# Transformer forward pass: attention blocks and routed mixture-of-experts feed-forward layers

A Trainium2 kernel in raw Bass, and a series of changes to it. Each change is traced through the code, then its result is given.

Each block projects queries, keys and values, runs attention over 8 batches of 8 head-pair slots, and then sends the tokens through 8 experts in pairs of 128-row tiles. In `attend` the tensor engine follows the list from `pe_order`: scores go to `sc` for a row maximum on the vector engine, and transposed scores go to `sT`, which the scalar engine exponentiates into four rotating `pT` buffers. The sync engine moves the maxima into `qs` and reloads one of four operand buffers as batches finish. In `experts` every engine except the sync engine walks the same pair index `q`, read from `tables.pairs`, and in the `lagged` mode the down projection of a pair runs behind the gate and up projection of the next. Counting semaphores such as `sT_mm`, `exped`, `timed`, `hl_made` and `y_mm` order all engines.

## The inputs

The reference program's inputs, by name, type and shape:

~~~text
x: float32 [8, 256, 256]
ctx_1024: float32 [8, 256, 256]
L0_xattn_Wq: float32 [256, 256]
L0_xattn_bq: float32 [256]
L0_xattn_Wk: float32 [256, 256]
L0_xattn_bk: float32 [256]
L0_xattn_Wv: float32 [256, 256]
L0_xattn_bv: float32 [256]
L0_xattn_Wo: float32 [256, 256]
L0_xattn_bo: float32 [256]
L0_ffn_router_weight: float32 [8, 256]
L0_ffn_w1: float32 [8, 512, 256]
L0_ffn_w2: float32 [8, 256, 256]
L1_xattn_Wq: float32 [256, 256]
L1_xattn_bq: float32 [256]
L1_xattn_Wk: float32 [256, 256]
L1_xattn_bk: float32 [256]
L1_xattn_Wv: float32 [256, 256]
L1_xattn_bv: float32 [256]
L1_ffn_router_w: float32 [8, 256]
L1_ffn_actor_w1: float32 [50, 256]
L1_ffn_actor_b1: float32 [50]
L1_ffn_actor_w2: float32 [6, 50]
L1_ffn_actor_b2: float32 [6]
L1_ffn_gate_w: float32 [8, 672, 256]
L1_ffn_up_w: float32 [8, 672, 256]
L1_ffn_down_w: float32 [8, 256, 672]
~~~

## The kernel

This version passes the check below. Parts that the changes do not touch are left out, as marked.

~~~python
import concourse.bass as bass
from concourse import mybir
from contextlib import ExitStack
F32 = mybir.dt.float32
F32R = mybir.dt.float32r
BF16 = mybir.dt.bfloat16
I32 = mybir.dt.int32
ALU = mybir.AluOpType
ACT = mybir.ActivationFunctionType
AXX = mybir.AxisListType.X
P = 128
B, S, D = 8, 256, 256
T = B * S
NT = T // P
TB = S // P
FC = D // P
NH, HD = 16, 16
NP = NH // 2
KR = 3 * HD
VW = 32
EPS = 1e-5
SCORE_SCALE = 0.25
GROUPS = 4
STEPS = 7
NBUF = 4
DIRECT = 2
LEAD = 12
class Mem:
    held = []
    def __init__(self, nc, tag):
        self.nc, self.tag, self.stack = nc, tag, ExitStack()
    def __enter__(self):
        return self
    def __exit__(self, *a):
        self.stack.close()
    def sb(self, name, shape, dt=F32):
        return self.stack.enter_context(self.nc.sbuf_tensor(f"{self.tag}_{name}", shape, dt))
    def ps(self, name, shape, dt=F32):
        return self.stack.enter_context(self.nc.psum_tensor(f"{self.tag}_{name}", shape, dt))
    def sem(self, name):
        Mem.held.append(self.nc.alloc_semaphore(f"{self.tag}_{name}"))
        return Mem.held[-1]
# ... lines 43 to 49 left out
class Chain:
    def __init__(self, eng, sem):
        self.eng, self.sem, self.n = eng, sem, 0
    def step(self, ins):
        self.n += 1
        ins.then_inc(self.sem, 1)
    def wait(self):
        self.eng.wait_ge(self.sem, self.n)
def loop(eng, n, body):
    body(0)
    with eng.Fori(1, n) as i:
        body(i)
def wait(eng, sem, value):
    if not (isinstance(value, int) and value <= 0):
        eng.wait_ge(sem, value)
class Norm:
    def __init__(self, m):
# ... lines 67 to 75 left out
    def statistics(self, dve, x_sb, g):
# ... lines 77 to 84 left out
        ve, y, z = self.ve[:, tiles], self.y[:, tiles], self.z[:, tiles]
        dve.tensor_scalar(ve, self.mv[:, tiles, 1], EPS, None, ALU.add).then_inc(self.steps, 1)
        dve.wait_ge(self.rooted, g + 1)
        dve.reciprocal(y, self.root_sb[:, tiles]).then_inc(self.steps, 1)
# ... lines 89 to 137 left out
    def wait(self, eng, b):
        loads = b // NBUF + (b % NBUF >= DIRECT)
        if loads:
            eng.wait_ge(self.q_in[b % NBUF], 96 * loads)
            eng.wait_ge(self.k_in[b % NBUF], 96 * loads)
# ... lines 143 to 151 left out
def project(nc, tag, x_sb, c_sb, ctx_sb, va, ident, his, los, srcs, bqk, bv, operands, first=None, acc=None):
    H = B // 2
    GT = NT // GROUPS
    nw = len(srcs)
    with Mem(nc, tag) as m:
# ... lines 157 to 196 left out
        with nc.Block() as block:
# ... lines 198 to 249 left out
            def _(pool):
                for b in range(B):
                    u, i = b % 2, b // 2
                    if first is not None:
                        pool.wait_ge(c_in[i], 16)
                    wait(pool, v_mm[u], i)
                    c = c_sb[:, :, b * S:(b + 1) * S]
                    pool.tensor_copy(ch[u][:], c).then_inc(ch_ready[u], 1)
                    pool.wait_ge(ch_ready[u], i + 1)
                    pool.tensor_tensor(cl[u][:], c, ch[u][:], ALU.subtract).then_inc(cl_ready[u], 1)
                    if b == 0:
                        if first is not None:
                            identity(pool, ident, zeroed).then_inc(ident_made, 1)
                        pool.memset(ones[:], 1.0).then_inc(ones_made, 1)
# ... lines 264 to 282 left out
                def values(i, u):
                    dve.wait_ge(v_mm[u], i + 1)
                    for t in range(TB):
                        dve.tensor_tensor(
                            va[:, 2 * (2 * i + u) + t, :, 0:HD],
                            pv[u][:, t, :].rearrange("p (h d) -> p h d", h=NH),
                            bvb[:].rearrange("p (h d) -> p h d", h=NH), ALU.add).then_inc(v_ready[u], 1)
# ... lines 290 to 315 left out
            def _(act):
                def high(n, i, u):
                    act.wait_ge(mm_ready[n][u], i + 1)
                    wait(act, stored[n][u], stored_by(i))
                    for j in range(2):
                        act.activation(qkh[n][u][:, j, :], pq[n][u][:, j, :], ACT.Identity,
                                       bias=bqk_sb[:, 2 * n + j:2 * n + j + 1]).then_inc(hi_ready[n][u], 1)
                def split(n):
                    act.wait_ge(w_in[n], 16)
                    act.activation(his[n][:], raws[n], ACT.Copy).then_inc(w_hi, 1)
                def normalise(i, u):
                    wait(act, xt_ready[u], i)
                    for t in range(TB):
                        norm.normalise(act, xn[u][:, t, :], x_sb, TB * (2 * i + u) + t, i).then_inc(xn_ready[u], 1)
                split(0)
                split(1)
                norm.root(act, 0)
                normalise(0, 0)
                split(2)
                act.wait_ge(biases, 32)
                high(1, 0, 0)
                def batches(i, last):
                    for u in range(2):
                        act.wait_ge(xt_ready[u], i + 1)
                        wait(act, mm_ready[0][u], i)
                        act.activation(xh[u][:], pt[u][:], ACT.Copy).then_inc(xh_ready[u], 1)
                        if u == 0 and not last:
                            norm.root(act, i + 1)
                        if not (last and u == 1):
                            normalise(*after(i, u))
                            high(1, *after(i, u))
                        high(0, i, u)
                rounds(batches)
                for n in range(3, nw):
                    split(n)
            @block.tensor
            def _(pe):
                def qk(n, wh, wl, ah, al, i, u):
                    wait(pe, lo_ready[n][u], 2 * i)
                    for j in range(2):
                        last = three_products(
# ... lines 357 to 360 left out
                def of_context(i, u):
                    pe.wait_ge(cl_ready[u], i + 1)
                    qk(1, wkh, wkl, ch[u], cl[u], i, u)
                    if i == 0:
                        pe.wait_ge(w_lo, 2)
                    wait(pe, v_ready[u], 2 * i)
                    for t in range(TB):
                        last = three_products(
# ... lines 369 to 376 left out
                def batches(i, last):
                    for u in range(2):
                        pe.wait_ge(xn_ready[u], 2 * i + 2)
                        wait(pe, xl_ready[u], i)
                        for t in range(TB):
                            for c in range(FC):
# ... lines 383 to 391 left out
def attend(nc, tag, x_sb, ctx_sb, va, ident, operands, bias=None):
    SLOTS = B * NP
    with Mem(nc, tag) as m:
        qs, ks = operands.qs, operands.ks
        pT = [m.sb(f"pT{n}", [P, 2, TB, S]) for n in range(4)]
        mx = [m.sb(f"mx{n}", [P, TB, NH]) for n in range(2)]
        nm = [m.sb(f"nm{n}", [NH, S], F32R) for n in range(2)]
        oT = [m.sb(f"oT{n}", [P, 2, 2 * S]) for n in range(2)]
        rs = m.sb("rs", [P, TB, NH])
        sc = [m.ps(f"sc{n}", [P, TB, S]) for n in range(2)]
        sT = [m.ps(f"sT{n}", [P, 2, 2 * S]) for n in range(2)]
        po = m.ps("po", [P, 2, S])
        pf = m.ps("pf", [P, 512])
        sc_mm, sc_max = m.sem("sc_mm"), m.sem("sc_max")
        mT_mm, nm_made, m_in = m.sem("mT_mm"), m.sem("nm_made"), m.sems("m_in", NBUF)
        sT_mm, exped = m.sem("sT_mm"), m.sem("exped")
        pv_mm, o_out = m.sem("pv_mm"), m.sem("o_out")
# ... lines 409 to 411 left out
        with nc.Block() as block:
            @block.sync
            def _(sp):
                if bias is not None:
                    sp.dma_start(bias_sb[:], bias.partition_broadcast(P)).then_inc(bias_in, 16)
                def maxima(b):
                    n = b % NBUF
                    sp.wait_ge(nm_made, b + 1)
                    for j in range(2):
                        row = 64 * j + KR
                        sp.dma_start(qs[n][row:row + 1, :, :].bitcast(F32), nm[b % 2][NP * j:NP * j + NP, :].bitcast(F32)).then_inc(m_in[n], 16)
                for b in range(DIRECT, NBUF):
                    operands.load(sp, b)
                for b in range(B):
                    maxima(b)
                    if b + 2 in range(NBUF, B):
                        sp.wait_ge(sT_mm, NP * (b + 2 - NBUF + 1))
                        operands.load(sp, b + 2)
            @block.gpsimd
            def _(pool):
                if bias is not None:
                    pool.wait_ge(bias_in, 16)
                for k in range(NT):
                    if bias is None:
                        pool.wait_ge(normed, k + 1)
                    pool.tensor_tensor(x_sb[:, k, :], x_sb[:, k, :],
                                       ctx_sb[:, k, :] if bias is None else bias_sb[:], ALU.add)
            @block.tensor
            def _(pe):
                def scores(n):
                    b, p = divmod(n, NP)
                    if p == 0:
                        operands.wait(pe, b)
                    for j in range(2):
                        rows = slice(64 * j, 64 * j + KR)
                        if n >= 1:
                            pe.wait_ge(sc_max, 2 * (n - 1) + j + 1)
                        for qt in range(TB):
                            last = pe.matmul(sc[j][:, qt, :], qs[b % NBUF][rows, p, qt * P:(qt + 1) * P],
                                             ks[b % NBUF][rows, p, :], start=True, stop=True)
                        last.then_inc(sc_mm, 1)
                def maxima_T(b):
                    pe.wait_ge(sc_max, 2 * NP * (b + 1))
                    for qt in range(TB):
                        last = pe.transpose(pf[0:NH, qt * P:(qt + 1) * P], mx[b % 2][:, qt, :], ident[:])
                    last.then_inc(mT_mm, 1)
                def scores_T(t):
                    b, p = divmod(t, NP)
                    if p == 0:
                        pe.wait_ge(m_in[b % NBUF], 32 * (b // NBUF + 1))
                    if t >= 2:
                        pe.wait_ge(exped, t - 1)
                    for j in range(2):
                        rows = slice(64 * j, 64 * j + KR + 1)
                        for kt in range(TB):
                            last = pe.matmul(sT[t % 2][:, j, kt * S:(kt + 1) * S],
                                             ks[b % NBUF][rows, p, kt * P:(kt + 1) * P],
                                             qs[b % NBUF][rows, p, :], start=True, stop=True)
                    last.then_inc(sT_mm, 1)
                def values(g):
                    b, gb = divmod(g, NP // 2)
                    pe.wait_ge(exped, 2 * g + 2)
                    if g % 2 == 0 and g >= 2:
                        pe.wait_ge(o_out, g // 2)
                    for kt in range(TB):
                        for c in range(4):
                            last = pe.matmul(po[32 * c:32 * c + VW, g % 2, :], va[:, TB * b + kt, 4 * gb + c, :],
                                             pT[(2 * g + c // 2) % 4][:, c % 2, kt, :],
                                             start=(kt == 0), stop=(kt == TB - 1))
                    last.then_inc(pv_mm, 1)
                def outputs_T(b, qt):
                    pe.wait_ge(o_out, 2 * b + 2)
                    for g in range(4):
# ... lines 485 to 488 left out
                for what, k in pe_order(SLOTS):
                    if what in ("mT", "oT"):
                        if shared is not None:
                            pe.wait_ge(nm_made if shared[0] == "mT" else normed, shared[1] + 1)
                        shared = what, k
                    if what == "sT":
                        scores_T(k)
                    elif what == "sc":
                        scores(k)
                    elif what == "mT":
                        maxima_T(k)
                    elif what == "pv":
                        values(k)
                    else:
                        outputs_T(k // TB, k % TB)
            @block.vector
            def _(dve):
                for n in range(SLOTS + LEAD + 6):
                    if n < SLOTS:
                        b, p = divmod(n, NP)
                        for j in range(2):
                            dve.wait_ge(sc_mm, 2 * n + j + 1)
                            if p == 0 and j == 0 and b >= 2:
                                dve.wait_ge(mT_mm, b - 1)
                            dve.tensor_reduce(mx[b % 2][:, :, NP * j + p], sc[j][:], AXX, ALU.max).then_inc(sc_max, 1)
                    if n >= 9 and (n - 9) % NP == 0 and (n - 9) // NP < B:
                        b = (n - 9) // NP
                        dve.wait_ge(mT_mm, b + 1)
                        if b >= 2:
                            dve.wait_ge(m_in[(b - 2) % NBUF], 32 * ((b - 2) // NBUF + 1))
                        dve.tensor_scalar(nm[b % 2][:], pf[0:NH, 0:S], -1.0, None, ALU.mult).then_inc(nm_made, 1)
                    t = n - LEAD
                    for qt in range(TB):
                        if t >= NP + 3 + qt and (t - NP - 3 - qt) % NP == 0 and (t - NP - 3 - qt) // NP < B:
                            k = TB * ((t - NP - 3 - qt) // NP) + qt
                            o = pf[:].rearrange("p (h w) -> p h w", w=VW)
                            dve.wait_ge(oT_mm, k + 1)
                            if k >= 1:
                                dve.wait_ge(normed, k)
                            dve.reciprocal(rs[:, k % 2, :], o[:, :, HD]).then_inc(recip, 1)
                            dve.wait_ge(recip, k + 1)
                            dve.tensor_tensor(ctx_sb[:, k, :].rearrange("p (h d) -> p h d", h=NH), o[:, :, 0:HD],
                                              rs[:, k % 2, :].unsqueeze(2).to_broadcast([P, NH, HD]),
                                              ALU.mult).then_inc(normed, 1)
            @block.scalar
            def _(act):
                for t in range(SLOTS + 2):
                    if t < SLOTS:
                        act.wait_ge(sT_mm, t + 1)
                        if t >= 4:
                            act.wait_ge(pv_mm, (t - 4) // 2 + 1)
                        act.activation(pT[t % 4][:].rearrange("p a b s -> p a (b s)"), sT[t % 2][:], ACT.Exp,
                                       scale=SCORE_SCALE).then_inc(exped, 1)
                    if t >= 5 and (t - 5) % 4 == 0 and (t - 5) // 4 < 2 * B:
                        h = (t - 5) // 4
                        act.wait_ge(pv_mm, 2 * h + 2)
                        if h >= 4 and h % 2 == 0:
                            act.wait_ge(oT_mm, TB * (h // 2 - 1))
                        act.activation(oT[(h // 2) % 2][:, h % 2, :], po[:].rearrange("p g s -> p (g s)"),
                                       ACT.Copy).then_inc(o_out, 1)
def pe_order(slots):
    order = []
    for n in range(slots + LEAD + 6):
        t = n - LEAD
        if 0 <= t < slots:
            order.append(("sT", t))
        if n < slots:
            order.append(("sc", n))
        if n >= 9 and (n - 9) % NP == 0 and (n - 9) // NP < B:
            order.append(("mT", (n - 9) // NP))
        if t >= 3 and (t - 3) % 2 == 0 and (t - 3) // 2 < slots // 2:
            order.append(("pv", (t - 3) // 2))
        for qt in range(TB):
            k = t - NP - 3 - qt
# ... lines 563 to 565 left out
def project_out(nc, tag, x_sb, ctx_sb, ident, w):
    with Mem(nc, tag) as m:
# ... lines 568 to 574 left out
        with nc.Block() as block:
            @block.tensor
            def _(pe):
                for b in range(B + 1):
                    if b < B:
                        u, i = b % 2, b // 2
                        wait(pe, l_ready[u], i)
                        for t in range(TB):
                            for c in range(FC):
                                last = pe.transpose(pt[u][:, c, t * P:(t + 1) * P],
                                                    ctx_sb[:, TB * b + t, c * P:(c + 1) * P], ident[:])
                        last.then_inc(t_mm[u], 1)
                    if b >= 1:
                        u, i = (b - 1) % 2, (b - 1) // 2
                        pe.wait_ge(l_ready[u], i + 1)
                        wait(pe, added[u], i)
                        for t in range(TB):
                            last = three_products(
                                pe, po[u][:, t, :],
                                (lambda c: ch[u][:, c, t * P:(t + 1) * P], lambda c: cl[u][:, c, t * P:(t + 1) * P]),
                                (lambda c: wh[:, c, :], lambda c: wl[:, c, :]), range(FC), True, True)
                        last.then_inc(o_mm[u], 1)
            @block.scalar
            def _(act):
                for b in range(B):
                    u, i = b % 2, b // 2
                    act.wait_ge(t_mm[u], i + 1)
                    wait(act, o_mm[u], i)
                    act.activation(ch[u][:], pt[u][:], ACT.Copy).then_inc(h_ready[u], 1)
            @block.vector
            def _(dve):
                for b in range(B + 1):
                    if b < B:
                        u, i = b % 2, b // 2
                        dve.wait_ge(h_ready[u], i + 1)
                        dve.tensor_tensor(cl[u][:], pt[u][:], ch[u][:], ALU.subtract).then_inc(l_ready[u], 1)
                    if b >= 1:
                        u, i = (b - 1) % 2, (b - 1) // 2
                        dve.wait_ge(o_mm[u], i + 1)
                        x = x_sb[:, TB * (b - 1):TB * b, :]
                        dve.tensor_tensor(x, po[u][:], x, ALU.add).then_inc(added[u], 1)
NE = 8
PAIR = 2 * P
HI = T // P
KINDS = 5
COLS = 2 * NE * (T // PAIR)
PAD_COLS = COLS + HI
AK = 6
I0, I1, A1 = 256, 672, 50
class Tables:
    def __init__(self, m):
        self.gather = m.sb("gather_rows", [P, PAD_COLS], I32)
        self.scatter = m.sb("scatter_rows", [P, PAD_COLS], I32)
        self.weight = m.sb("slot_weight", [P, PAD_COLS])
        self.pairs = m.sb("pairs", [P, 3, NE], I32)
def route(nc, tag, x_sb, ident, tables, weights, rows, acc, router, actor=None):
    A = actor["w1n"] if actor else 0
    R = NE + A
    with Mem(nc, tag) as m:
        norm = Norm(m)
        xn = m.sb("xn", [P, NT, D])
# ... lines 636 to 639 left out
        V = m.sb("value", [P, NT, NE])
        W = m.sb("w", [P, NT, NE])
        M = m.sb("mask", [P, NT, NE])
# ... lines 643 to 694 left out
        with nc.Block() as block:
            @block.sync
            def _(sp):
                sp.dma_start(rw[:], router.rearrange("(c p) n -> p c n", p=P)).then_inc(w_in, 16)
                n_in = 16
                if actor:
                    sp.dma_start(b1[:], actor["b1"].partition_broadcast(P)).then_inc(w_in, 16)
                    sp.dma_start(b2[:], actor["b2"].partition_broadcast(P)).then_inc(w_in, 16)
                    sp.dma_start(w2[:], actor["w2"]).then_inc(w_in, 16)
                    n_in = 64
                weights.load(sp, 0)
                sp.dma_start(acc[0][0:T, :].rearrange("(n p) d -> p n d", p=P), x_sb[:]).then_inc(acc_out, 16)
                sp.dma_start(acc[0][T:T + P, :], x_sb[:, 0, :]).then_inc(acc_out, 16)
                if len(acc) > 1:
                    sp.wait_ge(zeroed, 1)
                    sp.dma_start(acc[1].rearrange("(n p) d -> p n d", p=P),
                                 bc(zeros[:], [P, NT + 1, D])).then_inc(acc_out, 16)
                sp.wait_ge(xn_made, NT)
                sp.dma_start(rows.rearrange("(n p) d -> p n d", p=P), xn[:]).then_inc(rows_out, 16)
                weights.load(sp, 1)
                sp.wait_ge(acc_out, 16 * (1 + len(acc)))
                sp.wait_ge(rows_out, 16)
                sp.wait_ge(w_in, n_in)
            @block.gpsimd
            def _(pool):
                pool.memset(zeros[:], 0.0).then_inc(zeroed, 1)
                pool.memset(tril[:], 0.0).then_inc(consts, 1)
                pool.memset(allone[:], 1.0).then_inc(consts, 1)
                pool.memset(before[:], 0.0).then_inc(consts, 1)
                pool.iota(lanes[:], [[1, P]], base=0, channel_multiplier=0, allow_small_or_imprecise_dtypes=True).then_inc(consts, 1)
                pool.iota(lane1[:], [[0, 1]], base=1, channel_multiplier=1, allow_small_or_imprecise_dtypes=True).then_inc(consts, 1)
                pool.memset(packed[:], 0.0).then_inc(packed_zero, 1)
                pool.iota(spare[:], [[0, 1]], base=T + 1, channel_multiplier=1, allow_small_or_imprecise_dtypes=True).then_inc(consts, 1)
                if actor:
                    pool.iota(number[:], [[1, AK]], base=-AK, channel_multiplier=0, allow_small_or_imprecise_dtypes=True).then_inc(lanes_made, 1)
                pool.wait_ge(consts, 6)
                pool.affine_select(out=tril[:], in_=tril[:], compare_op=ALU.is_ge, fill=1.0, base=0,
                                   pattern=[[-1, P]], channel_multiplier=1).then_inc(consts, 1)
                pool.affine_select(out=before[:], in_=before[:], compare_op=ALU.is_ge, fill=1.0, base=0,
                                   pattern=[[-1, NE], [1, NE]], channel_multiplier=0).then_inc(consts, 1)
                pool.wait_ge(parts_ready, 2)
                for t in range(0, NT, 2):
                    for n in (1, 2):
                        pool.tensor_tensor(kind[:, t:t + 2, :, 2 + n, :], hot_hi[:, t:t + 2],
                                           bc(piece[n][:, t:t + 2].unsqueeze(3), [P, 2, NE, HI]), ALU.mult).then_inc(low_weight_made, 1)
# ... lines 740 to 779 left out
            def _(pe):
                pe.wait_ge(w_in, 64 if actor else 16)
                for t in range(NT + 1):
                    if t < NT:
                        u, i = t % 2, t // 2
                        pe.wait_ge(xn_made, t + 1)
                        wait(pe, xt_out[u], i)
                        for c in range(FC):
                            last = pe.transpose(pt[u][:, c * P:(c + 1) * P], xn[:, t, c * P:(c + 1) * P], ident[:])
                        last.then_inc(t_mm[u], 1)
                    if t >= 1:
                        u, i = (t - 1) % 2, (t - 1) // 2
                        pe.wait_ge(xt_out[u], i + 1)
                        wait(pe, lg_out[u], i)
                        for c in range(FC):
                            last = pe.matmul(pl[u][:, 0:R], xt[u][:, c, :], rw[:, c, :], start=(c == 0), stop=(c == FC - 1))
# ... lines 796 to 810 left out
                pe.matmul(pcount[:, 0, :, :], tril[:], M[:], start=True, stop=True)
                pe.matmul(pcount[:, 1, :, :], allone[:], M[:], start=True, stop=True).then_inc(counted, 1)
                pe.wait_ge(weight_made, 1)
                for t in range(NT):
# ... lines 815 to 824 left out
            def _(dve):
                chain = Chain(dve, step)
                def do(ins):
                    chain.step(ins)
                    chain.wait()
                def pairs_by_expert():
                    do(dve.tensor_scalar(cnt[:], cnt[:], PAIR - 1.0, float(PAIR), ALU.add, ALU.max))
                    do(dve.tensor_copy(tables.pairs[:, 0, :], cnt[:]))
                    do(dve.tensor_scalar(tables.pairs[:, 0, :], tables.pairs[:, 0, :], 8, None, ALU.arith_shift_right))
                    do(dve.tensor_copy(cnt[:], tables.pairs[:, 0, :]))
                    do(dve.tensor_tensor(ahead[:, 0], bc(cnt[:].unsqueeze(1), [P, NE, NE]), before[:], ALU.mult))
                    do(dve.tensor_reduce(rank[:, 0, :], ahead[:, 0], AXX, ALU.add))
                    dve.tensor_copy(tables.pairs[:, 1, :], rank[:, 0, :]).then_inc(paired, 1)
                    do(dve.tensor_tensor(rank[:, 0, :], rank[:, 0, :], cnt[:], ALU.add))
                    do(dve.tensor_scalar(tables.pairs[:, 2, :], rank[:, 0, :], -1.0, None, ALU.add))
                do(dve.memset(ahead[:], 0.0))
                dve.wait_ge(consts, 8)
                do(dve.tensor_copy(lanes16[:], lanes[:]))
                for g in range(GROUPS):
                    norm.statistics(dve, x_sb, g)
                    for t in range(NT)[g * NT // GROUPS:(g + 1) * NT // GROUPS]:
# ... lines 846 to 853 left out
                if actor:
                    dve.wait_ge(w_in, 64)
                    dve.tensor_tensor(ah[:], lg[:, :, NE:R], bc(b1[:].unsqueeze(1), [P, NT, A]), ALU.add).then_inc(a_in, 1)
                dve.wait_ge(from_exp, 1)
                if actor:
# ... lines 859 to 864 left out
                for e in range(NE):
                    for rest_of, op in (((0, e), ALU.is_ge), ((e + 1, NE), ALU.is_gt)):
                        a, b = rest_of
                        if b > a:
                            chain.step(dve.tensor_tensor(ahead[:, :, e, a:b], by[:, :, a:b],
                                                         bc(by[:, :, e:e + 1], [P, NT, b - a]), op))
                chain.wait()
                do(dve.tensor_reduce(rank[:], ahead[:], AXX, ALU.add))
                if actor:
# ... lines 874 to 882 left out
                    do(dve.tensor_scalar(tot[:], tot[:], AK + 1.0, None, ALU.add))
                    dve.tensor_tensor(M[:], rank[:], bc(tot[:].unsqueeze(2), [P, NT, NE]), ALU.is_lt).then_inc(masked, 1)
                    dve.wait_ge(masked, 1)
                    do(dve.tensor_tensor(W[:], V[:], M[:], ALU.mult))
                else:
                    dve.tensor_scalar(M[:], rank[:], 2.0, None, ALU.is_lt).then_inc(masked, 1)
                    dve.wait_ge(masked, 1)
                    do(dve.tensor_tensor(W[:], V[:], M[:], ALU.mult))
# ... lines 891 to 940 left out
class Weights:
    def __init__(self, m, gu, dn, inner, cw):
        self.gu, self.dn, self.inner, self.cw, self.NC = gu, dn, inner, cw, inner // cw
        self.graw = m.sb("graw", [P, FC, 2 * inner])
# ... lines 945 to 948 left out
    def load(self, sp, e):
        if e >= 1:
            sp.wait_ge(self.lo_made, 2 * self.NC * e)
        sp.dma_start(self.graw[:], self.gu[e].rearrange("(c p) n -> p c n", p=P)).then_inc(self.raw_in, 16)
        sp.dma_start(self.draw[:], self.dn[e].rearrange("(c p) n -> p c n", p=self.cw)).then_inc(self.raw_in, 16)
    def slices(self, e, c):
        g = slice(2 * self.cw * c, 2 * self.cw * (c + 1))
        return ((self.graw[:, :, g], self.gh[e % 2][:, :, g], self.gl[e % 2][:, :, g]),
                (self.draw[:, c, :], self.dh[e % 2][:, c, :], self.dl[e % 2][:, c, :]))
    def high(self, act, e, c):
        act.wait_ge(self.raw_in, 32 * (e + 1))
        for raw, hi, lo in self.slices(e, c):
            act.activation(hi, raw, ACT.Copy).then_inc(self.hi_made, 1)
    def low(self, dve, e, c):
        dve.wait_ge(self.hi_made, 2 * (self.NC * e + c + 1))
        for raw, hi, lo in self.slices(e, c):
            dve.tensor_tensor(lo, raw, hi, ALU.subtract).then_inc(self.lo_made, 1)
def experts(nc, tag, ident, tables, rows, acc, weights):
    NC, cw, inner = weights.NC, weights.cw, weights.inner
    gh, gl, dh, dl = weights.gh, weights.gl, weights.dh, weights.dl
    with Mem(nc, tag) as m:
# ... lines 970 to 980 left out
        NG = min(NC, 3)
# ... lines 982 to 989 left out
        def each(eng, body, between=None, opening=None):
            for e in range(NE):
                n = eng.value_load(tables.pairs[0:1, 0, e:e + 1], min_val=1, max_val=T // PAIR)
                first = eng.value_load(tables.pairs[0:1, 1, e:e + 1], min_val=e, max_val=e * (T // PAIR))
                if between:
                    between(e)
                if opening:
                    opening(e, first if e >= 1 else 0)
                    first, n = first + 1, n - 1
                with eng.Fori(0, n) as i:
                    body(e, first + i)
        def last_pair(eng, e):
            return eng.value_load(tables.pairs[0:1, 2, e:e + 1], min_val=e, max_val=COLS // 2)
        with nc.Block() as block:
            @block.sync
            def _(sp):
                for e in range(2, NE):
                    weights.load(sp, e)
                sp.wait_ge(weights.raw_in, 32 * NE)
            @block.gpsimd
            def _(pool):
                def settle(sem, value):
                    pool.wait_ge(sem, value)
                    pool.sem_inc(settled, 1)
                def gather(q, k):
                    pool.tensor_copy(gidx[:], tables.gather[:, bass.ds(2 * q, 2)]).then_inc(index_made, 1)
                    settle(index_made, k)
                    for t in range(2):
                        pool.indirect_dma_start(out=xg[:, t, :], out_offset=None, in_=rows,
                                                in_offset=bass.IndirectOffsetOnAxis(ap=gidx[:, t:t + 1], axis=0)
                                                ).then_inc(gathered, 16)
                def scatter(q, k):
                    settle(y_out, 2 * q + 2)
                    for t in range(2):
                        settle(scattered[t], 16 * q + 16)
                    pool.tensor_copy(sidx[:], tables.scatter[:, bass.ds(2 * q, 2)]).then_inc(index_made, 1)
                    settle(index_made, k)
                    for t in range(2):
                        if t == 1 and len(acc) == 1:
                            settle(scattered[0], 16 * q + 32)
                        pool.indirect_dma_start(out=acc[t % len(acc)], out_offset=bass.IndirectOffsetOnAxis(ap=sidx[:, t:t + 1], axis=0),
                                                in_=ys[:, t, :], in_offset=None, compute_op=ALU.add
                                                ).then_inc(scattered[t], 16)
                def pair(e, q):
                    settle(x_mm, q + 2)
                    if not lagged:
                        gather(q + 2, 2 * q + 3)
                        scatter(q, 2 * q + 4)
                    elif isinstance(q, int):
                        gather(2, 3)
                    else:
                        gather(q + 2, 2 * q + 2)
                        scatter(q - 1, 2 * q + 3)
                for t in range(2):
                    pool.dma_start(sidx[:, t:t + 1], tables.scatter[:, t:t + 1]).then_inc(scattered[t], 16)
                gather(0, 1)
                settle(x_mm, 1)
                gather(1, 2)
                each(pool, pair, opening=pair if lagged else None)
                end = last_pair(pool, NE - 1)
                if lagged:
                    scatter(end, 2 * end + 4)
                for t in range(2):
                    settle(scattered[t], 16 * end + 32)
                settle(gathered, 32 * end + 96)
            @block.tensor
            def _(pe):
                def transposes(q):
                    pe.wait_ge(gathered, 32 * q + 32)
                    for t in range(2):
                        for c in range(FC):
                            last = pe.transpose(px[:, c, t * P:(t + 1) * P], xg[:, t, c * P:(c + 1) * P], ident[:])
                    last.then_inc(x_mm, 1)
                def gate_up(e, q, before=None):
                    n = e % 2
                    pe.wait_ge(xl_made, q + 1)
                    for c in range(NC):
                        if c >= NG:
                            pe.wait_ge(timed, NC * q + c - NG + 1)
                        elif before is not None:
                            pe.wait_ge(timed, NC * before + c + 1)
                        for s in range(2):
                            cols = slice(s * inner + c * cw, s * inner + (c + 1) * cw)
                            last = three_products(pe, pg[c % NG][0:cw, s, :],
                                                  (lambda f: gh[n][:, f, cols], lambda f: gl[n][:, f, cols]),
                                                  (lambda f: xh[:, f, :], lambda f: xl[:, f, :]), range(FC), True, True)
                        last.then_inc(g_mm, 1)
                def down(e, q):
                    n = e % 2
                    for c in range(NC):
                        pe.wait_ge(hl_made, NC * q + c + 1)
                        for t in range(2):
                            cols = slice(t * P, (t + 1) * P)
                            for k, (a, b) in enumerate(((hh, dh[n]), (hl, dh[n]), (hh, dl[n]))):
                                last = pe.matmul(py[:, t, :], a[:, c, cols], b[:, c, :], start=(c == 0 and t == 0 and k == 0),
                                                 stop=(c == NC - 1 and k == 2), skip_group_check=True)
                    last.then_inc(y_mm, 1)
                def pair(e, q):
                    gate_up(e, q, q - 1 if lagged else None)
                    transposes(q + 1)
                    if lagged:
                        down(e, q - 1)
                    else:
                        down(e, q)
                def opening(e, q):
                    before = last_pair(pe, e - 1) if e >= 1 else None
                    gate_up(e, q, before)
                    transposes(q + 1)
                    if e >= 1:
                        down(e - 1, before)
                def between(e):
                    pe.wait_ge(weights.lo_made, 2 * NC * (e + 1))
                transposes(0)
                each(pe, pair, between, opening if lagged else None)
                if lagged:
                    down(NE - 1, last_pair(pe, NE - 1))
            @block.scalar
            def _(act):
                def xhigh(q):
                    act.wait_ge(x_mm, q + 1)
                    act.activation(xh[:], px[:], ACT.Copy).then_inc(xh_made, 1)
                def silu(q, c):
                    act.wait_ge(g_mm, NC * q + c + 1)
                    act.activation(sg[c % 2][:], pg[c % NG][0:cw, 0, :], ACT.Silu).then_inc(silued, 1)
                def high(q, c):
                    act.wait_ge(timed, NC * q + c + 1)
                    act.activation(hh[:, c, :], hf[c % 2][:], ACT.Copy).then_inc(hh_made, 1)
                def opening(e, q):
                    if not lagged and e >= 1:
                        act.wait_ge(y_mm, q)
                    pair(e, q, split=e + 1 < NE)
                def pair(e, q, split=False):
                    if lagged:
                        for c in range(NC):
                            silu(q, c)
                        xhigh(q + 1)
                        wait(act, y_mm, q)
                        for c in range(NC):
                            high(q, c)
                        for c in range(NC if split else 0):
                            weights.high(act, e + 1, c)
                        return
                    for c in range(NC):
                        silu(q, c)
                        if split:
                            weights.high(act, e + 1, c)
                        high(q, c)
                    xhigh(q + 1)
                xhigh(0)
                each(act, pair, opening=opening)
            @block.vector
            def _(dve):
                def xlow(q):
                    dve.wait_ge(xh_made, q + 1)
                    dve.tensor_tensor(xl[:], px[:], xh[:], ALU.subtract).then_inc(xl_made, 1)
                def times(q, c):
                    dve.wait_ge(silued, NC * q + c + 1)
                    dve.tensor_tensor(hf[c % 2][:], pg[c % NG][0:cw, 1, :], sg[c % 2][:], ALU.mult).then_inc(timed, 1)
                def low(q, c):
                    dve.wait_ge(hh_made, NC * q + c + 1)
                    dve.tensor_tensor(hl[:, c, :], hf[c % 2][:], hh[:, c, :], ALU.subtract).then_inc(hl_made, 1)
                def weigh(q):
                    dve.wait_ge(y_mm, q + 1)
                    for t in range(2):
                        dve.wait_ge(scattered[t], 16 * q + 16)
                        dve.tensor_scalar(ys[:, t, :], py[:, t, :], tables.weight[:, bass.ds(2 * q + t, 1)], None,
                                          ALU.mult).then_inc(y_out, 1)
                def opening(e, q):
                    pair(e, q, split=e + 1 < NE)
                def pair(e, q, split=False):
                    if lagged:
                        if not isinstance(q, int):
                            dve.wait_ge(hl_made, NC * q)
                        for c in range(NC):
                            times(q, c)
                        xlow(q + 1)
                        if not isinstance(q, int):
                            weigh(q - 1)
                        for c in range(NC):
                            low(q, c)
                        for c in range(NC if split else 0):
                            weights.low(dve, e + 1, c)
                        return
                    for c in range(NC):
                        times(q, c)
                        if split:
                            weights.low(dve, e + 1, c)
                        low(q, c)
                    xlow(q + 1)
                    weigh(q)
                xlow(0)
                each(dve, pair, opening=opening)
                if lagged:
                    weigh(last_pair(dve, NE - 1))
def moe(nc, tag, x_sb, ident, rows, acc, router, actor, gu, dn, inner, cw):
    with Mem(nc, tag) as m:
        tables = Tables(m)
        weights = Weights(m, gu, dn, inner, cw)
        route(nc, tag + "route", x_sb, ident, tables, weights, rows, acc, router, actor)
        experts(nc, tag + "experts", ident, tables, rows, acc, weights)
def attention(nc, tag, x_sb, c_sb, va, ident, scratch, weights, bqk, bv, bo=None, first=None, acc=None):
    with Mem(nc, tag) as m:
        ctx_sb = m.sb("ctx", [P, NT, D])
# ... lines 1193 to 1200 left out
def build(nc, a, out):
    Mem.held = []
    scratch = [nc.dram_tensor(n, (B, 2, P, S), F32, kind="Internal").ap() for n in ("qh", "ql", "kh", "kl")]
    rows = [nc.dram_tensor(f"rows{n}", (T, D), F32, kind="Internal").ap() for n in range(2)]
    acc = [[nc.dram_tensor(f"acc{t}", (T + P, D), F32, kind="Internal").ap() for t in range(2)], [out]]
# ... lines 1206 to 1236 left out
def kernel(**inputs):
# ... lines 1238 to 1242 left out
    aps = {k: nc.dram_tensor(f"in_{k}", x.shape, mybir.dt.from_np(x.dtype), kind="ExternalInput").ap()
           for k, x in arrays.items()}
    out = nc.dram_tensor("out", (T + P, D), F32, kind="ExternalOutput").ap()
# ... lines 1246 to 1249 left out
~~~

## The check

Each version is built for the chip and then run in the instruction-level simulator with its race detector on. The run must end, and the outputs must be finite and agree with the reference within bounds. A version can fail by a data race (a PSUM bank conflict among them), a semaphore race, a deadlock, NaN or inf, wrong values, a read of memory that it has not written, or a refusal by the build. The simulator fills memory that was never written with NaN and refuses most reads of bytes that still belong to an earlier tile.

## Change 1, to the kernel above

~~~diff
--- before.py
+++ after.py
@@ -626,7 +626,7 @@
         self.gather = m.sb("gather_rows", [P, PAD_COLS], I32)
         self.scatter = m.sb("scatter_rows", [P, PAD_COLS], I32)
         self.weight = m.sb("slot_weight", [P, PAD_COLS])
-        self.pairs = m.sb("pairs", [P, 3, NE], I32)
+        self.pairs = m.sb("pairs", [P, 2, NE], I32)
 def route(nc, tag, x_sb, ident, tables, weights, rows, acc, router, actor=None):
     A = actor["w1n"] if actor else 0
     R = NE + A
@@ -835,8 +835,6 @@
                     do(dve.tensor_tensor(ahead[:, 0], bc(cnt[:].unsqueeze(1), [P, NE, NE]), before[:], ALU.mult))
                     do(dve.tensor_reduce(rank[:, 0, :], ahead[:, 0], AXX, ALU.add))
                     dve.tensor_copy(tables.pairs[:, 1, :], rank[:, 0, :]).then_inc(paired, 1)
-                    do(dve.tensor_tensor(rank[:, 0, :], rank[:, 0, :], cnt[:], ALU.add))
-                    do(dve.tensor_scalar(tables.pairs[:, 2, :], rank[:, 0, :], -1.0, None, ALU.add))
                 do(dve.memset(ahead[:], 0.0))
                 dve.wait_ge(consts, 8)
                 do(dve.tensor_copy(lanes16[:], lanes[:]))
@@ -995,11 +993,11 @@
                     between(e)
                 if opening:
                     opening(e, first if e >= 1 else 0)
-                    first, n = first + 1, n - 1
-                with eng.Fori(0, n) as i:
+                with eng.Fori(1 if opening else 0, n) as i:
                     body(e, first + i)
-        def last_pair(eng, e):
-            return eng.value_load(tables.pairs[0:1, 2, e:e + 1], min_val=e, max_val=COLS // 2)
+        def pairs_in_all(eng):
+            return eng.value_load(tables.pairs[0:1, 1, NE - 1:NE], min_val=NE - 1, max_val=COLS // 2) \
+                + eng.value_load(tables.pairs[0:1, 0, NE - 1:NE], min_val=1, max_val=T // PAIR)
         with nc.Block() as block:
             @block.sync
             def _(sp):
@@ -1046,12 +1044,12 @@
                 settle(x_mm, 1)
                 gather(1, 2)
                 each(pool, pair, opening=pair if lagged else None)
-                end = last_pair(pool, NE - 1)
+                total = pairs_in_all(pool)
                 if lagged:
-                    scatter(end, 2 * end + 4)
+                    scatter(total - 1, 2 * total + 2)
                 for t in range(2):
-                    settle(scattered[t], 16 * end + 32)
-                settle(gathered, 32 * end + 96)
+                    settle(scattered[t], 16 * total + 16)
+                settle(gathered, 32 * total + 64)
             @block.tensor
             def _(pe):
                 def transposes(q):
@@ -1060,14 +1058,12 @@
                         for c in range(FC):
                             last = pe.transpose(px[:, c, t * P:(t + 1) * P], xg[:, t, c * P:(c + 1) * P], ident[:])
                     last.then_inc(x_mm, 1)
-                def gate_up(e, q, before=None):
+                def gate_up(e, q):
                     n = e % 2
                     pe.wait_ge(xl_made, q + 1)
                     for c in range(NC):
-                        if c >= NG:
+                        if c >= NG or (lagged and not isinstance(q, int)):
                             pe.wait_ge(timed, NC * q + c - NG + 1)
-                        elif before is not None:
-                            pe.wait_ge(timed, NC * before + c + 1)
                         for s in range(2):
                             cols = slice(s * inner + c * cw, s * inner + (c + 1) * cw)
                             last = three_products(pe, pg[c % NG][0:cw, s, :],
@@ -1085,24 +1081,23 @@
                                                  stop=(c == NC - 1 and k == 2), skip_group_check=True)
                     last.then_inc(y_mm, 1)
                 def pair(e, q):
-                    gate_up(e, q, q - 1 if lagged else None)
+                    gate_up(e, q)
                     transposes(q + 1)
                     if lagged:
                         down(e, q - 1)
                     else:
                         down(e, q)
                 def opening(e, q):
-                    before = last_pair(pe, e - 1) if e >= 1 else None
-                    gate_up(e, q, before)
+                    gate_up(e, q)
                     transposes(q + 1)
                     if e >= 1:
-                        down(e - 1, before)
+                        down(e - 1, q - 1)
                 def between(e):
                     pe.wait_ge(weights.lo_made, 2 * NC * (e + 1))
                 transposes(0)
                 each(pe, pair, between, opening if lagged else None)
                 if lagged:
-                    down(NE - 1, last_pair(pe, NE - 1))
+                    down(NE - 1, pairs_in_all(pe) - 1)
             @block.scalar
             def _(act):
                 def xhigh(q):
@@ -1158,8 +1153,6 @@
                     pair(e, q, split=e + 1 < NE)
                 def pair(e, q, split=False):
                     if lagged:
-                        if not isinstance(q, int):
-                            dve.wait_ge(hl_made, NC * q)
                         for c in range(NC):
                             times(q, c)
                         xlow(q + 1)
@@ -1180,7 +1173,7 @@
                 xlow(0)
                 each(dve, pair, opening=opening)
                 if lagged:
-                    weigh(last_pair(dve, NE - 1))
+                    weigh(pairs_in_all(dve) - 1)
 def moe(nc, tag, x_sb, ident, rows, acc, router, actor, gu, dn, inner, cw):
     with Mem(nc, tag) as m:
         tables = Tables(m)
~~~

The change drops row 2 of `tables.pairs`, derives the last pair from `first` and `pairs_in_all`, starts the loops at 1 after an `opening`, and removes the `hl_made` wait before `times`. Two things are to be checked: whether `q - 1` and `pairs_in_all` minus one name the pair that `last_pair` named, and whether `times` overwrites `hf` only after `high` and `low` have read the previous pair.

Row 0 of `tables.pairs` holds each expert's pair count and row 1 the pairs ahead of it. For `e >= 1` the `q` of `opening` is row 1 of `e`, which is row 1 plus row 0 of `e - 1`, so `q - 1` is that expert's last pair. `pairs_in_all` adds both rows of expert 7, so `total - 1` equals the old `end`, and `2 * total + 2` equals `2 * end + 4`.

In lagged mode DVE runs pair 0 as every `times`, `xlow(1)`, then every `low`. On the first `Fori` trip of expert 0, `times(1, 0)` overwrites `hf[0]`, which `low(0, 0)` reads. It waits on `silued`, which follows `g_mm`. `gate_up` there waited for `xl_made` 2 and `timed`, raised by `xlow(1)` and `times`, both ahead of `low(0, 0)`. `hl_made` reports `low`, and PE waits for it in `down`, after that `gate_up`.

No semaphore orders the read before the write. The Trainium skill's page "VectorE: DVE Perf Modes" reports stale data for same-engine reads behind writes, not for this case; the rule broken is the race detector's.

Verdict: it fails with a data race.

Result: the version failed with a data race.

~~~text
RaceCondition: Single-core race (core 0)
WRITE(m0experts_hf0) without proper synchronization with prior op READ(m0experts_hf0) which is DVE instruction #581, but this WRITE is only synchronized with DVE instructions through #580.
Prior Instruction I-7070 : DVE TensorTensor wait:S[m0experts_hh_made]>=1 out=[dt.float32r@m0experts_hl_set:[[512, 128], [1, 256]]] in=[dt.float32@m0experts_hf0_set:[[256, 128], [1, 256]], dt.float32r@m0experts_hh_set:[[512, 128], [1, 256]]] op=AluOpType.subtract  update:S[m0experts_hl_made]++1
Current Instruction I-7089 : DVE TensorTensor wait:S[m0experts_silued]>=R[DVE_tmp_7086] out=[dt.float32@m0experts_hf0_set:[[256, 128], [1, 256]]] in=[dt.float32@m0experts_pg0_set+256:[[512, 128], [1, 256]], dt.float32@m0experts_sg0_set:[[256, 128], [1, 256]]] op=AluOpType.mult  update:S[m0experts_timed]++1
~~~

## Change 2, to the kernel above

~~~diff
--- before.py
+++ after.py
@@ -24,6 +24,7 @@
 STEPS = 7
 NBUF = 4
 DIRECT = 2
+BANKS = 3
 LEAD = 12
 class Mem:
     held = []
@@ -398,8 +399,8 @@
         nm = [m.sb(f"nm{n}", [NH, S], F32R) for n in range(2)]
         oT = [m.sb(f"oT{n}", [P, 2, 2 * S]) for n in range(2)]
         rs = m.sb("rs", [P, TB, NH])
-        sc = [m.ps(f"sc{n}", [P, TB, S]) for n in range(2)]
-        sT = [m.ps(f"sT{n}", [P, 2, 2 * S]) for n in range(2)]
+        sc = [m.ps(f"sc{n}", [P, TB, S]) for n in range(BANKS)]
+        sT = [m.ps(f"sT{n}", [P, TB * S]) for n in range(BANKS)]
         po = m.ps("po", [P, 2, S])
         pf = m.ps("pf", [P, 512])
         sc_mm, sc_max = m.sem("sc_mm"), m.sem("sc_max")
@@ -438,39 +439,39 @@
                                        ctx_sb[:, k, :] if bias is None else bias_sb[:], ALU.add)
             @block.tensor
             def _(pe):
-                def scores(n):
+                def scores(n, j):
                     b, p = divmod(n, NP)
-                    if p == 0:
+                    if p == 0 and j == 0:
                         operands.wait(pe, b)
-                    for j in range(2):
-                        rows = slice(64 * j, 64 * j + KR)
-                        if n >= 1:
-                            pe.wait_ge(sc_max, 2 * (n - 1) + j + 1)
-                        for qt in range(TB):
-                            last = pe.matmul(sc[j][:, qt, :], qs[b % NBUF][rows, p, qt * P:(qt + 1) * P],
-                                             ks[b % NBUF][rows, p, :], start=True, stop=True)
-                        last.then_inc(sc_mm, 1)
+                    rows = slice(64 * j, 64 * j + KR)
+                    h = 2 * n + j
+                    if h >= BANKS:
+                        pe.wait_ge(sc_max, h - BANKS + 1)
+                    for qt in range(TB):
+                        last = pe.matmul(sc[h % BANKS][:, qt, :], qs[b % NBUF][rows, p, qt * P:(qt + 1) * P],
+                                         ks[b % NBUF][rows, p, :], start=True, stop=True)
+                    last.then_inc(sc_mm, 1)
                 def maxima_T(b):
                     pe.wait_ge(sc_max, 2 * NP * (b + 1))
                     for qt in range(TB):
                         last = pe.transpose(pf[0:NH, qt * P:(qt + 1) * P], mx[b % 2][:, qt, :], ident[:])
                     last.then_inc(mT_mm, 1)
-                def scores_T(t):
+                def scores_T(t, j):
                     b, p = divmod(t, NP)
-                    if p == 0:
+                    if p == 0 and j == 0:
                         pe.wait_ge(m_in[b % NBUF], 32 * (b // NBUF + 1))
-                    if t >= 2:
-                        pe.wait_ge(exped, t - 1)
-                    for j in range(2):
-                        rows = slice(64 * j, 64 * j + KR + 1)
-                        for kt in range(TB):
-                            last = pe.matmul(sT[t % 2][:, j, kt * S:(kt + 1) * S],
-                                             ks[b % NBUF][rows, p, kt * P:(kt + 1) * P],
-                                             qs[b % NBUF][rows, p, :], start=True, stop=True)
+                    h = 2 * t + j
+                    if h >= BANKS:
+                        pe.wait_ge(exped, h - BANKS + 1)
+                    rows = slice(64 * j, 64 * j + KR + 1)
+                    for kt in range(TB):
+                        last = pe.matmul(sT[h % BANKS][:, kt * S:(kt + 1) * S],
+                                         ks[b % NBUF][rows, p, kt * P:(kt + 1) * P],
+                                         qs[b % NBUF][rows, p, :], start=True, stop=True)
                     last.then_inc(sT_mm, 1)
                 def values(g):
                     b, gb = divmod(g, NP // 2)
-                    pe.wait_ge(exped, 2 * g + 2)
+                    pe.wait_ge(exped, 4 * g + 4)
                     if g % 2 == 0 and g >= 2:
                         pe.wait_ge(o_out, g // 2)
                     for kt in range(TB):
@@ -492,9 +493,9 @@
                             pe.wait_ge(nm_made if shared[0] == "mT" else normed, shared[1] + 1)
                         shared = what, k
                     if what == "sT":
-                        scores_T(k)
+                        scores_T(k // 2, k % 2)
                     elif what == "sc":
-                        scores(k)
+                        scores(k // 2, k % 2)
                     elif what == "mT":
                         maxima_T(k)
                     elif what == "pv":
@@ -510,7 +511,7 @@
                             dve.wait_ge(sc_mm, 2 * n + j + 1)
                             if p == 0 and j == 0 and b >= 2:
                                 dve.wait_ge(mT_mm, b - 1)
-                            dve.tensor_reduce(mx[b % 2][:, :, NP * j + p], sc[j][:], AXX, ALU.max).then_inc(sc_max, 1)
+                            dve.tensor_reduce(mx[b % 2][:, :, NP * j + p], sc[(2 * n + j) % BANKS][:], AXX, ALU.max).then_inc(sc_max, 1)
                     if n >= 9 and (n - 9) % NP == 0 and (n - 9) // NP < B:
                         b = (n - 9) // NP
                         dve.wait_ge(mT_mm, b + 1)
@@ -534,11 +535,13 @@
             def _(act):
                 for t in range(SLOTS + 2):
                     if t < SLOTS:
-                        act.wait_ge(sT_mm, t + 1)
                         if t >= 4:
                             act.wait_ge(pv_mm, (t - 4) // 2 + 1)
-                        act.activation(pT[t % 4][:].rearrange("p a b s -> p a (b s)"), sT[t % 2][:], ACT.Exp,
-                                       scale=SCORE_SCALE).then_inc(exped, 1)
+                        for j in range(2):
+                            h = 2 * t + j
+                            act.wait_ge(sT_mm, h + 1)
+                            act.activation(pT[t % 4][:, j].rearrange("p b s -> p (b s)"), sT[h % BANKS][:], ACT.Exp,
+                                           scale=SCORE_SCALE).then_inc(exped, 1)
                     if t >= 5 and (t - 5) % 4 == 0 and (t - 5) // 4 < 2 * B:
                         h = (t - 5) // 4
                         act.wait_ge(pv_mm, 2 * h + 2)
@@ -550,10 +553,11 @@
     order = []
     for n in range(slots + LEAD + 6):
         t = n - LEAD
-        if 0 <= t < slots:
-            order.append(("sT", t))
-        if n < slots:
-            order.append(("sc", n))
+        for j in range(2):
+            if 0 <= t < slots:
+                order.append(("sT", 2 * t + j))
+            if n < slots:
+                order.append(("sc", 2 * n + j))
         if n >= 9 and (n - 9) % NP == 0 and (n - 9) // NP < B:
             order.append(("mT", (n - 9) // NP))
         if t >= 3 and (t - 3) % 2 == 0 and (t - 3) // 2 < slots // 2:
~~~

The change splits each slot's score and exponent work into two halves, which rotate over three `sc` and three `sT` banks, with `sT_mm` and `exped` counted per half. Two things are to be checked: whether each wait on `sc_max` and `exped` covers the last read of the bank reused, and whether `operands.load` on the sync engine follows the last `scores_T` read of the buffers it overwrites.

DVE raises `sc_max` once per half, in the order of `h`, so `h - BANKS + 1` means that half `h - 3` has been reduced. That half was the last user of `sc[h % BANKS]`. ACT raises `exped` once per half in the same order, so the same count covers the last read of `sT[h % BANKS]`. `values(g)` reads slots `2g` and `2g + 1`, whose last half is increment `4g + 4`. Three plus three banks with `po` and `pf` make 8.

`sT_mm` now rises 16 times per batch, and SP waits only for 8(b - 1) before `operands.load(sp, b + 2)`, while batch b - 2 ends at 16(b - 1). `maxima(b)` stands ahead and waits for `nm_made` b + 1, hence for `mT_mm` b + 1. `pe_order` places that transpose after slot t = 8b - 3, whose second half waited for `exped` 16b - 7. ACT's half with that number had waited for `sT_mm` 16b - 7, which exceeds 16b - 16. Every read of batch b - 2 therefore precedes the load.

Verdict: it passes the check.

Result: the version passed the check.

## Change 3, on top of change 2

~~~diff
--- before.py
+++ after.py
@@ -24,7 +24,6 @@
 STEPS = 7
 NBUF = 4
 DIRECT = 2
-BANKS = 3
 LEAD = 12
 class Mem:
     held = []
@@ -399,8 +398,8 @@
         nm = [m.sb(f"nm{n}", [NH, S], F32R) for n in range(2)]
         oT = [m.sb(f"oT{n}", [P, 2, 2 * S]) for n in range(2)]
         rs = m.sb("rs", [P, TB, NH])
-        sc = [m.ps(f"sc{n}", [P, TB, S]) for n in range(BANKS)]
-        sT = [m.ps(f"sT{n}", [P, TB * S]) for n in range(BANKS)]
+        sc = [m.ps(f"sc{n}", [P, TB, S]) for n in range(2)]
+        sT = [m.ps(f"sT{n}", [P, 2, 2 * S]) for n in range(2)]
         po = m.ps("po", [P, 2, S])
         pf = m.ps("pf", [P, 512])
         sc_mm, sc_max = m.sem("sc_mm"), m.sem("sc_max")
@@ -444,11 +443,10 @@
                     if p == 0 and j == 0:
                         operands.wait(pe, b)
                     rows = slice(64 * j, 64 * j + KR)
-                    h = 2 * n + j
-                    if h >= BANKS:
-                        pe.wait_ge(sc_max, h - BANKS + 1)
+                    if n >= 1:
+                        pe.wait_ge(sc_max, 2 * (n - 1) + j + 1)
                     for qt in range(TB):
-                        last = pe.matmul(sc[h % BANKS][:, qt, :], qs[b % NBUF][rows, p, qt * P:(qt + 1) * P],
+                        last = pe.matmul(sc[j][:, qt, :], qs[b % NBUF][rows, p, qt * P:(qt + 1) * P],
                                          ks[b % NBUF][rows, p, :], start=True, stop=True)
                     last.then_inc(sc_mm, 1)
                 def maxima_T(b):
@@ -460,18 +458,18 @@
                     b, p = divmod(t, NP)
                     if p == 0 and j == 0:
                         pe.wait_ge(m_in[b % NBUF], 32 * (b // NBUF + 1))
-                    h = 2 * t + j
-                    if h >= BANKS:
-                        pe.wait_ge(exped, h - BANKS + 1)
+                    if t >= 2 and j == 0:
+                        pe.wait_ge(exped, t - 1)
                     rows = slice(64 * j, 64 * j + KR + 1)
                     for kt in range(TB):
-                        last = pe.matmul(sT[h % BANKS][:, kt * S:(kt + 1) * S],
+                        last = pe.matmul(sT[t % 2][:, j, kt * S:(kt + 1) * S],
                                          ks[b % NBUF][rows, p, kt * P:(kt + 1) * P],
                                          qs[b % NBUF][rows, p, :], start=True, stop=True)
-                    last.then_inc(sT_mm, 1)
+                    if j == 1:
+                        last.then_inc(sT_mm, 1)
                 def values(g):
                     b, gb = divmod(g, NP // 2)
-                    pe.wait_ge(exped, 4 * g + 4)
+                    pe.wait_ge(exped, 2 * g + 2)
                     if g % 2 == 0 and g >= 2:
                         pe.wait_ge(o_out, g // 2)
                     for kt in range(TB):
@@ -511,7 +509,7 @@
                             dve.wait_ge(sc_mm, 2 * n + j + 1)
                             if p == 0 and j == 0 and b >= 2:
                                 dve.wait_ge(mT_mm, b - 1)
-                            dve.tensor_reduce(mx[b % 2][:, :, NP * j + p], sc[(2 * n + j) % BANKS][:], AXX, ALU.max).then_inc(sc_max, 1)
+                            dve.tensor_reduce(mx[b % 2][:, :, NP * j + p], sc[j][:], AXX, ALU.max).then_inc(sc_max, 1)
                     if n >= 9 and (n - 9) % NP == 0 and (n - 9) // NP < B:
                         b = (n - 9) // NP
                         dve.wait_ge(mT_mm, b + 1)
@@ -535,13 +533,11 @@
             def _(act):
                 for t in range(SLOTS + 2):
                     if t < SLOTS:
+                        act.wait_ge(sT_mm, t + 1)
                         if t >= 4:
                             act.wait_ge(pv_mm, (t - 4) // 2 + 1)
-                        for j in range(2):
-                            h = 2 * t + j
-                            act.wait_ge(sT_mm, h + 1)
-                            act.activation(pT[t % 4][:, j].rearrange("p b s -> p (b s)"), sT[h % BANKS][:], ACT.Exp,
-                                           scale=SCORE_SCALE).then_inc(exped, 1)
+                        act.activation(pT[t % 4][:].rearrange("p a b s -> p a (b s)"), sT[t % 2][:], ACT.Exp,
+                                       scale=SCORE_SCALE).then_inc(exped, 1)
                     if t >= 5 and (t - 5) % 4 == 0 and (t - 5) // 4 < 2 * B:
                         h = (t - 5) // 4
                         act.wait_ge(pv_mm, 2 * h + 2)
~~~

The change returns `sc` and `sT` to two buffers each and `sT_mm` and `exped` to one count per slot, while `pe_order` still interleaves the halves. Two things are to be checked: whether the `sT_mm` increment at `j == 1` covers both halves that the activation reads, and whether the waits on `exped` and `sc_max` can all be met in the interleaved order.

Slot `t` has its half 0 matmuls ahead of its half 1 matmuls in the PE queue, with at most one half of `scores` between them. Only the last matmul at `j == 1` raises `sT_mm`. The Trainium skill's page "TensorE: Matmul & The Clock Gate" states that matmuls complete in program order, so count `t + 1` covers both halves that the activation reads. The same count makes 8(b - 1) on SP the end of batch b - 2, so the reload there is ordered too.

Each step of `pe_order` that has both kinds issues `sT` half 0, `sc` half 0, `sT` half 1, `sc` half 1. At `j == 0` slot `t` waits for `exped` t - 1, the activation of slot t - 2, the last reader of `sT[t % 2]`. That activation needs `sT_mm` t - 1 and the `values` group (t - 6) // 2, which PE issues by step t - 3. `scores(n, j)` waits for `sc_max` 2(n - 1) + j + 1, the reduction of `sc[j]` for slot n - 1, whose matmuls stand one step earlier. Each of these waits looks back in the queue, so each is met.

Verdict: it passes the check.

Result: the version passed the check.

## Change 4, to the kernel above

~~~diff
--- before.py
+++ after.py
@@ -1108,32 +1108,19 @@
                 def xhigh(q):
                     act.wait_ge(x_mm, q + 1)
                     act.activation(xh[:], px[:], ACT.Copy).then_inc(xh_made, 1)
-                def silu(q, c):
-                    act.wait_ge(g_mm, NC * q + c + 1)
-                    act.activation(sg[c % 2][:], pg[c % NG][0:cw, 0, :], ACT.Silu).then_inc(silued, 1)
-                def high(q, c):
-                    act.wait_ge(timed, NC * q + c + 1)
-                    act.activation(hh[:, c, :], hf[c % 2][:], ACT.Copy).then_inc(hh_made, 1)
                 def opening(e, q):
-                    if not lagged and e >= 1:
+                    if e >= 1:
                         act.wait_ge(y_mm, q)
                     pair(e, q, split=e + 1 < NE)
                 def pair(e, q, split=False):
-                    if lagged:
-                        for c in range(NC):
-                            silu(q, c)
-                        xhigh(q + 1)
-                        wait(act, y_mm, q)
-                        for c in range(NC):
-                            high(q, c)
-                        for c in range(NC if split else 0):
-                            weights.high(act, e + 1, c)
-                        return
                     for c in range(NC):
-                        silu(q, c)
+                        k = NC * q + c + 1
+                        act.wait_ge(g_mm, k)
+                        act.activation(sg[c % 2][:], pg[c % NG][0:cw, 0, :], ACT.Silu).then_inc(silued, 1)
                         if split:
                             weights.high(act, e + 1, c)
-                        high(q, c)
+                        act.wait_ge(timed, k)
+                        act.activation(hh[:, c, :], hf[c % 2][:], ACT.Copy).then_inc(hh_made, 1)
                     xhigh(q + 1)
                 xhigh(0)
                 each(act, pair, opening=opening)
~~~

The change gives the scalar engine one body for both modes, alternating `Silu` and the copy into `hh` per chunk, with a `y_mm` wait only in `opening` for `e >= 1`. Two things are to be checked: whether that `y_mm` wait can be met when `lagged` is set, and whether in every pair `down` has finished reading `hh` before the copy overwrites it.

For `e >= 1` the lagged `opening` on PE runs `gate_up(e, q, before)`, `transposes(q + 1)` and `down(e - 1, before)`, with `before` equal to `q - 1`. These need `xl_made` q + 1, and `timed` and `hl_made` of pair q - 1, which rest on ACT work queued ahead of `act.wait_ge(y_mm, q)`. The gather of pair q + 1 was issued in the pool's pair q - 1. None needs the `Silu` of pair `q`, so that wait can be met.

`hh` has one slot per chunk, reused by every pair. In a pair reached through `Fori` the copy into `hh[:, 0, :]` has no wait of its own except for `timed` NC * q + 1. That count comes from `times`, which waits for `silued`, which follows `g_mm` from `gate_up(e, q)`. PE's lagged `pair` issues `down(e, q - 1)` after that `gate_up` and after `transposes(q + 1)`, which may stall on `gathered`. DVE's `hl_made` wait shows `low` done, not `down`.

ACT can thus overwrite chunk 0 while `down` for pair q - 1 still reads it as `a[:, c, cols]`: a data race.

Verdict: it fails with a data race.

Result: the version failed with a data race.

~~~text
RaceCondition: Single-core race (core 0)
WRITE(m0experts_hh) without proper synchronization with prior op READ(m0experts_hh) which is PE instruction #1553, but this WRITE is only synchronized with PE instructions through #1534.
Prior Instruction I-5350 :  PE Matmult out=[dt.float32@m0experts_py_set:[[512, 128], [1, 256]]] in=[dt.float32r@m0_dl0_set:[[512, 128], [1, 256]], dt.float32r@m0experts_hh_set:[[512, 128], [1, 128]]] start_tensor_calc=False stop_tensor_calc=False tile_size=(128, 128) tile_position=(0, 0) 
Current Instruction I-6545 : ACT Activation wait:S[m0experts_timed]>=R[Activation_tmp_6540] out=[dt.float32r@m0experts_hh_set:[[512, 128], [1, 256]]] in=[dt.float32@m0experts_hf0_set:[[256, 128], [1, 256]], 0, 1, 0] func=ActivationFunctionType.Copy  update:S[m0experts_hh_made]++1
~~~

## Change 5, on top of change 2

~~~diff
--- before.py
+++ after.py
@@ -426,7 +426,7 @@
                 for b in range(B):
                     maxima(b)
                     if b + 2 in range(NBUF, B):
-                        sp.wait_ge(sT_mm, NP * (b + 2 - NBUF + 1))
+                        sp.wait_ge(sT_mm, NH * (b + 2 - NBUF + 1))
                         operands.load(sp, b + 2)
             @block.gpsimd
             def _(pool):
~~~

The change raises the `sT_mm` count for which the sync engine waits before `operands.load(sp, b + 2)` from a multiple of `NP` to the same multiple of `NH`. Two things are to be checked: whether the new count marks the last `scores_T` read of the batch whose buffers are reloaded, and whether the tensor engine can reach it without a later `maxima` or load from the sync engine.

In the version it starts from, every call `scores_T(t, j)` ends with `last.then_inc(sT_mm, 1)`, so a batch of `NP` = 8 slots raises `sT_mm` 16 times. For b = 2 to 5, `operands.load(sp, b + 2)` overwrites the buffers of batch b - 2, whose last half is number 16(b - 1). With `NH` = 16 the wait asks for 16 * (b + 2 - 4 + 1) = 16(b - 1): 16, 32, 48 and 64. Each is exactly the increment of the last `scores_T` read of that batch.

SP reaches this wait only after `maxima(b)`, which waits for `nm_made` b + 1. DVE raises that after `mT_mm` b + 1, and `pe_order` puts the transpose behind both halves of slot t = 8b - 3. The second half had waited for `exped` 16b - 7, and ACT's half of that number for `sT_mm` 16b - 7. For b = 2 that is 25 against the 16 asked for. The count is therefore already present when SP begins to wait, with no later `maxima` or load needed, and no circle can close.

Verdict: it passes the check.

Result: the version passed the check.
